# A change to a kernel

A Trainium2 kernel in Tile for eight cores. Each change is traced through the code before it is run; then its result is given, and at the end why.

## The inputs

From the reference program:

~~~python
kernel_name = 'mk_seq_preln_d1_jaxref_r4_1f2186'
~~~

The reference program's inputs, by name, type and shape, before any split over the cores:

~~~text
L0_attn_x: bfloat16 [1, 4096, 512]
L0_attn_A_log: bfloat16 [512, 16]
L0_attn_D: bfloat16 [512]
L0_attn_x_proj_w: bfloat16 [160, 512]
L0_attn_dt_proj_w: bfloat16 [512, 128]
L0_attn_dt_proj_b: bfloat16 [512]
L0_ffn_router_logits: bfloat16 [512, 8]
L0_ffn_gating_einsum: bfloat16 [8, 2, 512, 512]
L0_ffn_linear: bfloat16 [8, 512, 512]
L0_ffn_per_expert_scale: bfloat16 [8]
L0_ffn_router_scale: bfloat16 [512]
~~~

## The kernel

This version passes the check below. Lines that stand in the diff are not repeated here, as marked.

~~~python
import concourse.tile as tile
import concourse.bass as bass
from concourse import mybir
# ... lines 4 to 15 stand in the diff
        "L0_ffn_gating_einsum": (MESH, None, None, None),
    }
def kernel(tc, ins, outs):
    nc = tc.nc
# ... lines 20 to 300 stand in the diff
~~~

## The check

Each version is built for the chip and then run in the instruction-level simulator with its race detector on. The run must end, and the outputs must be finite and agree with the reference within bounds. A version can fail by a data race, a semaphore race, a deadlock, NaN or inf, wrong values, a read of memory that it has not written, or a refusal by the build. The simulator fills memory that was never written with NaN and refuses most reads of bytes that still belong to an earlier tile. Tile gives a tile its slot at its first write; tiles of one tag take their slots in the order in which the code first writes them, while other ready work may be reordered; a deadlock over slots is found when the kernel is built. The race detector takes semaphore waits and drains, with what follows from them, as order. Queue order serves between TensorE's matmuls and transposes, except in the row-tile case below; on another engine it does not order a compute instruction's write after an earlier compute instruction's read, whatever the distance. It also counts as data races, when nothing orders them, two engines on one PSUM bank and 32-partition quadrant, reads included; two matmuls from different row tiles of one tiling mode into one bank and quadrant; and two Pool instructions in which different Q7 cores both read or both write the same 16 partitions, the cores being counted from each operand's start partition. A wait on an engine's compute instruction covers its earlier compute instructions. Most reads of SBUF or PSUM bytes last written under another tensor's name are refused, padding included.

## Change 1, to the kernel above

~~~diff
--- before.py
+++ after.py
@@ -4,12 +4,15 @@
 from concourse.kernels.custom_comms.mesh import tile_mesh_allgather_device, tile_mesh_alltoall_device
 F32 = mybir.dt.float32
 BF = mybir.dt.bfloat16
-I32 = mybir.dt.int32
 OP = mybir.AluOpType
 AF = mybir.ActivationFunctionType
 AX = mybir.AxisListType
+ET = mybir.EngineType
 G = [list(range(8))]
 MESH = ("core_a", "core_b", "hbm")
+CH = [128, 128, 128, 128]
+NC = len(CH)
+BASE = [8 * sum(CH[:c]) for c in range(NC)]
 def input_shard_spec():
     return {
         "L0_attn_A_log": (MESH, None),
@@ -20,281 +23,441 @@
     x = ins["L0_attn_x"]
     out = outs[0]
     pid = nc.sync.partition_id()
-    with tc.sbuf_pool(name="w", bufs=1) as W, tc.sbuf_pool(name="per", bufs=1) as S:
-        pro_cm = tc.sbuf_pool(name="pro", bufs=1)
-        P = pro_cm.__enter__()
-        nhalf = S.tile([128, 1], F32, name="nhalf")
+    dld = [nc.dram_tensor(f"dld{c}", [64, 8, n], F32) for c, n in enumerate(CH)]
+    bcd = [nc.dram_tensor(f"bcd{c}", [32, 8, n], F32) for c, n in enumerate(CH)]
+    ogd = [nc.dram_tensor(f"ogd{c}", [n, 8, 512], BF) for c, n in enumerate(CH)]
+    with tc.sbuf_pool(name="w", bufs=1) as W, tc.sbuf_pool(name="sc", bufs=2) as A:
+        early_cm = tc.sbuf_pool(name="early", bufs=1)
+        E = early_cm.__enter__()
+        xb = W.tile([128, NC, 512], BF, name="xb")
+        wx = E.tile([128, 512], BF, name="wx")
+        wbc = E.tile([32, 512], BF, name="wbc")
+        wdt = E.tile([128, 4, 128], BF, name="wdt")
+        brow = W.tile([1, 8, 2, 64], BF, name="brow")
+        gl = E.tile([128, 8, 512], BF, name="gl")
+        dbc = W.tile([128, 512], BF, name="dbc")
+        alog = E.tile([8, 128], BF, name="alog")
+        rw = E.tile([128, 4, 8], BF, name="rw")
+        rs = E.tile([4, 128], BF, name="rs")
+        pes = W.tile([128, 8], BF, name="pes")
+        def ldx(c):
+            n = CH[c]
+            nc.sync.dma_start(out=xb[0:n, c, :], in_=x[0, bass.ds(pid * n + BASE[c], n), :])
+        nc.scalar.dma_start(out=wx[:], in_=ins["L0_attn_x_proj_w"][0:128, :])
+        nc.scalar.dma_start(out=wdt[:], in_=ins["L0_attn_dt_proj_w"].rearrange("(a p) r -> p a r", p=128))
+        ldx(0)
+        nc.sync.dma_start(out=wbc[:], in_=ins["L0_attn_x_proj_w"][128:160, :])
+        for k in range(2):
+            nc.sync.dma_start(out=brow[:, :, k, :], in_=ins["L0_attn_dt_proj_b"].rearrange("(o s d) -> o s d", o=1, s=8))
+        nc.sync.dma_start(out=gl[:], in_=ins["L0_ffn_gating_einsum"][0].rearrange("g (a p) f -> p (g a) f", p=128))
+        nc.sync.dma_start(out=alog[:], in_=ins["L0_attn_A_log"].rearrange("(j d) n -> j (d n)", j=8))
+        nc.sync.dma_start(out=dbc[:], in_=ins["L0_attn_D"][:].partition_broadcast(128))
+        for c in range(1, NC):
+            ldx(c)
+        nc.sync.dma_start(out=rw[:], in_=ins["L0_ffn_router_logits"].rearrange("(a p) e -> p a e", p=128))
+        nc.sync.dma_start(out=rs[:], in_=ins["L0_ffn_router_scale"].rearrange("(a p) -> a p", p=128))
+        nc.sync.dma_start(out=pes[:], in_=ins["L0_ffn_per_expert_scale"][:].partition_broadcast(128))
+        nhalf = W.tile([128, 1], F32, name="nhalf")
+        idb = W.tile([128, 128], BF, name="idb")
+        idf = W.tile([128, 128], F32, name="idf")
+        seld = W.tile([128, 8, 128], BF, name="seld")
+        idd = W.tile([128, 2, 128], BF, name="idd")
+        sel32 = W.tile([128, 4, 32], F32, name="sel32")
+        ones = W.tile([1, 128], BF, name="ones")
         nc.vector.memset(nhalf[:], -0.5)
-        def rsqrt(o, i, eps):
-            nc.vector.tensor_scalar(o, i, eps, None, OP.add)
-            nc.gpsimd.tensor_tensor(o, o, nhalf[:], OP.pow)
-        xb = P.tile([128, 4, 512], BF, name="xb")
-        for q in range(4):
-            nc.sync.dma_start(out=xb[:, q, :], in_=x[0, bass.ds(pid * 128 + q * 1024, 128), :])
-        wx = P.tile([128, 512], BF, name="wx")
-        wbc = P.tile([64, 512], BF, name="wbc")
-        wdt = P.tile([128, 4, 128], BF, name="wdt")
-        nc.scalar.dma_start(out=wx[:], in_=ins["L0_attn_x_proj_w"][0:128, :])
-        nc.scalar.dma_start(out=wbc[0:32, :], in_=ins["L0_attn_x_proj_w"][128:160, :])
-        nc.scalar.dma_start(out=wbc[32:64, :], in_=ins["L0_attn_x_proj_w"][128:160, :])
-        nc.scalar.dma_start(out=wdt[:], in_=ins["L0_attn_dt_proj_w"].rearrange("(a p) r -> p a r", p=128))
-        alog = P.tile([8, 128], BF, name="alog")
-        nc.scalar.dma_start(out=alog[:], in_=ins["L0_attn_A_log"].rearrange("(j d) n -> j (d n)", j=8))
-        bt = P.tile([8, 2, 64], BF, name="bt")
-        for k in range(2):
-            nc.scalar.dma_start(out=bt[:, k, :], in_=ins["L0_attn_dt_proj_b"].rearrange("(s d) -> s d", s=8))
-        gl = P.tile([128, 8, 512], BF, name="gl")
-        nc.sync.dma_start(out=gl[:], in_=ins["L0_ffn_gating_einsum"][0].rearrange("g (a p) f -> p (g a) f", p=128))
-        rw = P.tile([128, 4, 8], BF, name="rw")
-        nc.scalar.dma_start(out=rw[:], in_=ins["L0_ffn_router_logits"].rearrange("(a p) e -> p a e", p=128))
-        rs = P.tile([4, 128], BF, name="rs")
-        nc.scalar.dma_start(out=rs[:], in_=ins["L0_ffn_router_scale"].rearrange("(a p) -> a p", p=128))
-        dbc = P.tile([128, 512], BF, name="dbc")
-        nc.scalar.dma_start(out=dbc[:], in_=ins["L0_attn_D"][:].partition_broadcast(128))
-        pes = S.tile([128, 8], BF, name="pes")
-        nc.scalar.dma_start(out=pes[:], in_=ins["L0_ffn_per_expert_scale"][:].partition_broadcast(128))
-        lin = W.tile([128, 8, 4, 512], BF, name="lin")
-        for e in range(8):
-            nc.sync.dma_start(out=lin[:, e], in_=ins["L0_ffn_linear"][e].rearrange("(a p) f -> p a f", p=128))
-        idb = S.tile([128, 128], BF, name="idb")
-        idf = S.tile([128, 128], F32, name="idf")
-        seld = S.tile([128, 8, 128], BF, name="seld")
-        selb = S.tile([64, 2, 128], BF, name="selb")
-        idd = P.tile([128, 2, 128], BF, name="idd")
-        sel8 = S.tile([128, 8], F32, name="sel8")
-        if True:
-            C = P
-            it = C.tile([128, 128], F32, name="it")
-            t1 = C.tile([128, 1024], BF, name="t1")
-            kw = dict(allow_small_or_imprecise_dtypes=True)
-            nc.gpsimd.iota(it[:, 0:128], pattern=[[-1, 128]], base=0, channel_multiplier=1, **kw)
-            nc.vector.tensor_scalar(idf[:], it[:, 0:128], 0.0, None, OP.is_equal)
-            nc.vector.tensor_copy(idb[:], idf[:])
-            it2 = C.tile([128, 2, 2, 64], F32, name="it2")
-            nc.gpsimd.iota(it2[:], pattern=[[-64, 2], [0, 2], [-1, 64]], base=0, channel_multiplier=1, **kw)
-            nc.vector.tensor_scalar(idd[:], it2[:].rearrange("p a b c -> p a (b c)"), 0.0, None, OP.is_equal)
-            it3 = C.tile([128, 8, 8, 16], BF, name="it3")
+        nc.vector.memset(ones[:], 1.0)
+        kw = dict(allow_small_or_imprecise_dtypes=True)
+        it = E.tile([128, 128], F32, name="it")
+        nc.gpsimd.iota(it[:], pattern=[[-1, 128]], base=0, channel_multiplier=1, **kw)
+        nc.vector.tensor_scalar(idf[:], it[:], 0.0, None, OP.is_equal)
+        nc.vector.tensor_copy(idb[:], idf[:])
+        it2 = E.tile([128, 2, 2, 64], F32, name="it2")
+        nc.gpsimd.iota(it2[:], pattern=[[-64, 2], [0, 2], [-1, 64]], base=0, channel_multiplier=1, **kw)
+        nc.vector.tensor_scalar(idd[:], it2[:].rearrange("p a b c -> p a (b c)"), 0.0, None, OP.is_equal)
+        def consts():
+            t1 = E.tile([128, 1024], BF, name="t1")
+            it3 = E.tile([128, 8, 8, 16], BF, name="it3")
             nc.gpsimd.iota(it3[:], pattern=[[-8, 8], [-1, 8], [0, 16]], base=0, channel_multiplier=1, **kw)
             i3 = it3[:].rearrange("p a b c -> p (a b c)")
-            sd = seld[:].rearrange("p a b -> p (a b)")
             nc.vector.tensor_scalar(t1[:], i3, 0.0, None, OP.is_equal)
-            nc.vector.scalar_tensor_tensor(sd, i3, 64.0, t1[:], OP.is_equal, OP.add)
-            it4 = C.tile([64, 2, 8, 16], F32, name="it4")
-            nc.gpsimd.iota(it4[:], pattern=[[-16, 2], [0, 8], [-1, 16]], base=0, channel_multiplier=1, **kw)
-            i4 = it4[:].rearrange("p a b c -> p (a b c)")
-            nc.vector.tensor_scalar(t1[0:64, 0:256], i4, 0.0, None, OP.is_equal)
-            nc.vector.scalar_tensor_tensor(selb[:].rearrange("p a b -> p (a b)"), i4, 32.0, t1[0:64, 0:256], OP.is_equal, OP.add)
-            it5 = C.tile([128, 8], F32, name="it5")
-            nc.gpsimd.iota(it5[:], pattern=[[-16, 8]], base=0, channel_multiplier=1, **kw)
-            nc.vector.tensor_scalar(t1[:, 0:8], it5[:], 0.0, None, OP.is_ge)
-            nc.vector.scalar_tensor_tensor(sel8[:], it5[:], 15.0, t1[:, 0:8], OP.is_le, OP.mult)
-        wxT = P.tile([128, 4, 128], BF, name="wxT")
-        wbcT = P.tile([128, 4, 64], BF, name="wbcT")
-        wdtT = P.tile([128, 8, 2, 64], BF, name="wdtT")
-        asc = S.tile([128, 8], F32, name="asc")
-        bias = P.tile([128, 8], F32, name="bias")
-        rwf = S.tile([128, 4, 8], F32, name="rwf")
+            nc.vector.scalar_tensor_tensor(seld[:].rearrange("p a b -> p (a b)"), i3, 64.0, t1[:], OP.is_equal, OP.add)
+            it5 = E.tile([128, 4, 32], F32, name="it5")
+            t2 = E.tile([128, 128], F32, name="t2")
+            nc.gpsimd.iota(it5[:], pattern=[[128, 4], [-16, 32]], base=0, channel_multiplier=1, **kw)
+            i5 = it5[:].rearrange("p a b -> p (a b)")
+            nc.vector.tensor_scalar(t2[:], i5, 0.0, None, OP.is_ge)
+            nc.vector.scalar_tensor_tensor(sel32[:].rearrange("p a b -> p (a b)"), i5, 15.0, t2[:], OP.is_le, OP.mult)
+        wxT = W.tile([128, 4, 128], BF, name="wxT")
+        wbcT = W.tile([128, 4, 32], BF, name="wbcT")
+        wdtT = W.tile([128, 8, 2, 64], BF, name="wdtT")
+        asc = W.tile([128, 8], F32, name="asc")
+        rwf = W.tile([128, 4, 8], F32, name="rwf")
         wg = W.tile([128, 8, 4, 1024], BF, name="wg")
-        xd = S.tile([128, 4, 512], F32, name="xd")
-        recd = S.tile([128, 8, 512], BF, name="recd")
-        recu = S.tile([128, 8, 512], BF, name="recu")
-        recb = S.tile([64, 8, 512], BF, name="recb")
-        with tc.psum_pool(name="pps", bufs=1) as PP:
-            uh = P.tile([128, 4, 512], BF, name="uh")
-            ul = P.tile([128, 4, 512], BF, name="ul")
-            for q in range(4):
-                st = P.tile([128, 6], F32, name="st", bufs=4)
-                mv = P.tile([128, 2], F32, name="mv", bufs=4)
-                rstd = P.tile([128, 1], F32, name="rstd", bufs=4)
-                nc.vector.bn_stats(st[:], xb[:, q, :])
-                nc.vector.bn_aggr(mv[:], st[:])
-                rsqrt(rstd[:], mv[:, 1:2], 1e-5)
-                u = P.tile([128, 512], F32, name="u", bufs=2)
-                nc.vector.tensor_scalar(u[:], xb[:, q, :], mv[:, 0:1], rstd[:], OP.subtract, OP.mult)
-                nc.scalar.copy(uh[:, q, :], u[:])
-                nc.vector.tensor_sub(ul[:, q, :], u[:], uh[:, q, :])
-                nc.gpsimd.tensor_mul(xd[:, q, :], u[:], dbc[:])
-                nc.gpsimd.tensor_add(xd[:, q, :], xd[:, q, :], xb[:, q, :])
-            tp = PP.tile([128, 4, 128], BF, name="tp", bufs=2)
-            for a in range(4):
-                nc.tensor.transpose(tp[:, a, :], wx[:, a * 128:(a + 1) * 128], idb[:])
-            nc.scalar.copy(wxT[:], tp[:])
-            tp = PP.tile([128, 4, 128], BF, name="tp", bufs=2)
-            for a in range(4):
-                nc.tensor.transpose(tp[:, a, 0:64], wbc[:, a * 128:(a + 1) * 128], idb[0:64, 0:64])
-            nc.scalar.copy(wbcT[:], tp[:, :, 0:64])
-            tp = PP.tile([128, 4, 128], BF, name="tp", bufs=2)
-            for a in range(4):
-                nc.tensor.transpose(tp[:, a, :], wdt[:, a, :], idb[:])
-            for k in range(2):
-                nc.scalar.copy(wdtT[:, :, k, :], tp[:].rearrange("p a (s d) -> p (a s) d", s=2))
-            sm = PP.tile([128, 128], BF, name="sm")
-            nc.tensor.transpose(sm[:, 0:8], alog[:], idb[0:8, 0:8])
-            nc.tensor.transpose(sm[:, 16:24], bt[:].rearrange("p a b -> p (a b)"), idb[0:8, 0:8])
-            nc.tensor.transpose(sm[:, 32:36], rs[:], idb[0:4, 0:4])
-            nc.scalar.activation(asc[:], sm[:, 0:8], AF.Exp)
-            nc.vector.tensor_scalar(asc[:], asc[:], -1.0, None, OP.mult)
-            nc.vector.tensor_copy(bias[:], sm[:, 16:24])
-            rsT = P.tile([128, 4], F32, name="rsT")
-            nc.vector.tensor_scalar(rsT[:], sm[:, 32:36], float(512.0 ** -0.5), None, OP.mult)
-            for a in range(4):
-                nc.vector.tensor_scalar(rwf[:, a, :], rw[:, a, :], rsT[:, a:a + 1], None, OP.mult)
-            uT = P.tile([128, 4, 2, 512], BF, name="uT")
-            for a in range(4):
-                tpu = PP.tile([128, 2, 512], BF, name="tpu", bufs=2)
+        hlast = W.tile([128, 8], F32, name="hlast")
+        with tc.psum_pool(name="qps", bufs=1) as Q:
+            def bank(tag, shape, dt=F32):
+                return Q.tile(shape, dt, name=tag, bufs=2)
+            xds, recus, BCs = {}, {}, {}
+            def prologue(c):
+                n = CH[c]
+                st = A.tile([128, 6], F32, name="st")
+                mv = A.tile([128, 2], F32, name="mv")
+                rstd = A.tile([128, 1], F32, name="rstd")
+                xc = xb[0:n, c, :]
+                nc.vector.bn_stats(st[0:n], xc)
+                nc.vector.bn_aggr(mv[0:n], st[0:n])
+                nc.vector.tensor_scalar(rstd[0:n], mv[0:n, 1:2], 1e-5, None, OP.add)
+                nc.gpsimd.tensor_tensor(rstd[0:n], rstd[0:n], nhalf[0:n], OP.pow)
+                yield
+                u = A.tile([128, 512], F32, name="u", bufs=1)
+                uh = A.tile([128, 512], BF, name="uh", bufs=1)
+                ul = A.tile([128, 512], BF, name="ul", bufs=1)
+                nc.vector.tensor_scalar(u[0:n], xc, mv[0:n, 0:1], rstd[0:n], OP.subtract, OP.mult)
+                nc.scalar.copy(uh[0:n], u[0:n])
+                nc.vector.tensor_sub(ul[0:n], u[0:n], uh[0:n])
+                xd = A.tile([128, 512], F32, name="xd")
+                nc.gpsimd.tensor_mul(xd[0:n], u[0:n], dbc[0:n])
+                nc.gpsimd.tensor_add(xd[0:n], xd[0:n], xc)
+                xds[c] = xd
+                yield
+                uT = A.tile([128, 4, 2, n], BF, name="uT", bufs=1)
                 for k, src in enumerate((uh, ul)):
-                    for q in range(4):
-                        nc.tensor.transpose(tpu[:, k, q * 128:(q + 1) * 128], src[:, q, a * 128:(a + 1) * 128], idb[:])
-                nc.vector.tensor_copy(uT[:, a], tpu[:])
-            ps_r = PP.tile([128, 512], F32, name="psa", bufs=2)
-            ps_b = PP.tile([128, 512], F32, name="psa", bufs=2)
-            for a in range(4):
+                    tp = bank("gp", [128, 4, n], BF)
+                    for a in range(4):
+                        nc.tensor.transpose(tp[:, a, :], src[0:n, a * 128:(a + 1) * 128], idb[0:n, 0:n])
+                    if k:
+                        nc.vector.tensor_copy(uT[:, :, k, :], tp[:])
+                    else:
+                        nc.scalar.copy(uT[:, :, k, :], tp[:])
+                yield
+                ps_r = bank("up", [128, n])
+                ps_b = bank("up", [32, n])
+                for dst, w in ((ps_r, wxT), (ps_b, wbcT)):
+                    for k in range(2):
+                        for a in range(4):
+                            nc.tensor.matmul(dst[:], w[:, a, :], uT[:, a, k, :], start=(a + k == 0), stop=(a + k == 4))
+                drh = A.tile([128, n], BF, name="drh", bufs=1)
+                drl = A.tile([128, n], BF, name="drl", bufs=1)
+                nc.scalar.copy(drh[:], ps_r[:])
+                nc.vector.tensor_sub(drl[:], ps_r[:], drh[:])
+                paybc = A.tile([32, n], F32, name="paybc", bufs=1)
+                nc.scalar.copy(paybc[:], ps_b[:])
+                yield
+                sp = A.tile([128, 8, n], F32, name="sp", bufs=1)
+                payu = A.tile([128, 8, n], BF, name="payu", bufs=1)
+                for hf in range(2):
+                    ps = bank("gp", [128, 4, n])
+                    for i in range(4):
+                        s = 4 * hf + i
+                        nc.tensor.matmul(ps[:, i, :], brow[:, s].rearrange("p a b -> p (a b)"), ones[:, 0:n], start=True, stop=False)
+                        lw = wdtT[:, s].rearrange("p a b -> p (a b)")
+                        nc.tensor.matmul(ps[:, i, :], lw, drh[:], start=False, stop=False)
+                        nc.tensor.matmul(ps[:, i, :], lw, drl[:], start=False, stop=True)
+                    nc.scalar.activation(sp[:, 4 * hf:4 * hf + 4, :], ps[:], AF.Softplus)
+                for hf in range(2):
+                    pu = bank("up", [128, 4, n])
+                    for i in range(4):
+                        s = 4 * hf + i
+                        for k in range(2):
+                            nc.tensor.matmul(pu[:, i, :], idd[:, s % 2, :], uT[:, s // 2, k, :], start=(k == 0), stop=(k == 1))
+                    sl = slice(4 * hf, 4 * hf + 4)
+                    nc.vector.tensor_mul(payu[0:64, sl, :], sp[0:64, sl, :], pu[0:64])
+                    nc.vector.tensor_mul(sp[64:128, sl, :], sp[64:128, sl, :], pu[64:128])
+                tile_mesh_alltoall_device(tc, dld[c][:], sp[0:64], replica_groups=G)
+                yield
+                nc.scalar.copy(payu[64:128], sp[64:128])
+                nc.vector.tensor_sub(payu[64:128], sp[64:128], payu[64:128])
+                recu = A.tile([128, 8, n], BF, name="recu")
+                tile_mesh_allgather_device(tc, bcd[c][:], paybc[:], "R p f -> S p R f", replica_groups=G)
+                tile_mesh_alltoall_device(tc, recu[:], payu[:], replica_groups=G)
+                recus[c] = recu
+                yield
+            def ldbc(c):
+                T = 8 * CH[c]
+                r = []
                 for k in range(2):
-                    nc.tensor.matmul(ps_r[:], wxT[:, a, :], uT[:, a, k, :], start=(a + k == 0), stop=(a + k == 4))
-            for a in range(4):
+                    t = A.tile([128, T], F32, name="Bq" if k == 0 else "Cq")
+                    nc.sync.dma_start(out=t[:], in_=bcd[c][16 * k:16 * k + 16].rearrange("p r t -> p (r t)").unsqueeze(0).broadcast_to([8, 16, T]))
+                    r.append(t)
+                BCs[c] = r
+            def wprep():
+                tp = bank("gp", [128, 4, 128], BF)
+                for a in range(4):
+                    nc.tensor.transpose(tp[:, a, :], wx[:, a * 128:(a + 1) * 128], idb[:])
+                nc.scalar.copy(wxT[:], tp[:])
+                tp = bank("gp", [128, 4, 128], BF)
+                for a in range(4):
+                    nc.tensor.transpose(tp[:, a, :], wdt[:, a, :], idb[:])
                 for k in range(2):
-                    nc.tensor.matmul(ps_b[0:64, :], wbcT[:, a, :], uT[:, a, k, :], start=(a + k == 0), stop=(a + k == 4))
-            drh = P.tile([128, 512], BF, name="drh")
-            drl = P.tile([128, 512], BF, name="drl")
-            nc.scalar.copy(drh[:], ps_r[:])
-            nc.vector.tensor_sub(drl[:], ps_r[:], drh[:])
-            paybc = P.tile([64, 512], BF, name="paybc")
-            nc.scalar.copy(paybc[:], ps_b[0:64, :])
-            nc.vector.tensor_sub(paybc[32:64, :], ps_b[32:64, :], paybc[32:64, :])
-            payd = P.tile([128, 8, 512], BF, name="payd", tag="pay", bufs=2)
-            payu = P.tile([128, 8, 512], BF, name="payu", tag="pay", bufs=2)
-            for s in range(8):
-                delta = P.tile([128, 512], F32, name="delta", bufs=2)
-                duf = P.tile([128, 512], F32, name="duf", bufs=2)
-                ps = PP.tile([128, 512], F32, name="psa", bufs=2)
-                lw = wdtT[:, s].rearrange("p a b -> p (a b)")
-                nc.tensor.matmul(ps[:], lw, drh[:], start=True, stop=False)
-                nc.tensor.matmul(ps[:], lw, drl[:], start=False, stop=True)
-                nc.scalar.activation(delta[:], ps[:], AF.Softplus, bias=bias[:, s:s + 1])
-                nc.scalar.copy(payd[:, s, :], delta[:])
-                nc.gpsimd.tensor_sub(payd[64:128, s, :], delta[64:128, :], payd[64:128, s, :])
-                pu = PP.tile([128, 512], F32, name="pu", bufs=1)
-                for k in range(2):
-                    nc.tensor.matmul(pu[:], idd[:, s % 2, :], uT[:, s // 2, k, :], start=(k == 0), stop=(k == 1))
-                nc.vector.tensor_mul(duf[:], delta[:], pu[:])
-                nc.vector.tensor_copy(payu[:, s, :], duf[:])
-                nc.vector.tensor_sub(payu[64:128, s, :], duf[64:128, :], payu[64:128, s, :])
-            tile_mesh_alltoall_device(tc, recd[:], payd[:], replica_groups=G)
-            tile_mesh_alltoall_device(tc, recu[:], payu[:], replica_groups=G)
-            tile_mesh_allgather_device(tc, recb[:], paybc[:], "R p f -> S p R f", replica_groups=G)
-            wgT = P.tile([128, 4, 1024], BF, name="wgT", tag="pay", bufs=2)
-            for a in range(4):
-                tpu = PP.tile([128, 2, 512], BF, name="tpu", bufs=2)
+                    nc.vector.tensor_copy(wdtT[:, :, k, :], tp[:].rearrange("p a (s d) -> p (a s) d", s=2))
+                tp = bank("up", [128, 4, 32], BF)
+                for a in range(4):
+                    nc.tensor.transpose(tp[:, a, :], wbc[:, a * 128:(a + 1) * 128], idb[0:32, 0:32])
+                nc.scalar.copy(wbcT[:], tp[:])
+            def wprep2():
+                sm = bank("up", [128, 64], BF)
+                nc.tensor.transpose(sm[:, 0:8], alog[:], idb[0:8, 0:8])
+                nc.tensor.transpose(sm[:, 32:36], rs[:], idb[0:4, 0:4])
+                nc.scalar.activation(asc[:], sm[:, 0:8], AF.Exp)
+                nc.vector.tensor_scalar(asc[:], asc[:], -1.0, None, OP.mult)
+                rsT = E.tile([128, 4], F32, name="rsT")
+                nc.vector.tensor_scalar(rsT[:], sm[:, 32:36], float(512.0 ** -0.5), None, OP.mult)
+                for a in range(4):
+                    nc.vector.tensor_scalar(rwf[:, a, :], rw[:, a, :], rsT[:, a:a + 1], None, OP.mult)
+            wgT = E.tile([128, 4, 1024], BF, name="wgT")
+            def wgate(a):
+                tpu = Q.tile([128, 2, 512], BF, name="du")
                 for m in range(8):
                     nc.tensor.transpose(tpu[:, m // 4, (m % 4) * 128:(m % 4 + 1) * 128], gl[:, m, a * 128:(a + 1) * 128], idb[:])
                 nc.vector.tensor_copy(wgT[:, a, :], tpu[:].rearrange("p a b -> p (a b)"))
-            tile_mesh_allgather_device(tc, wg[:].rearrange("p r a h -> p r (a h)"), wgT[:].rearrange("p a h -> p (a h)"),
-                                       "R p f -> S p R f", replica_groups=G)
-        pro_cm.__exit__(None, None, None)
-        with tc.sbuf_pool(name="sc", bufs=2) as A, tc.psum_pool(name="qps", bufs=1) as Q:
-            hlast = S.tile([128, 8], F32, name="hlast")
-            yrs = {}
-            def scan(q):
-                Bq = A.tile([128, 1024], F32, name="Bq", bufs=1)
-                Cq = A.tile([128, 1024], F32, name="Cq", bufs=1)
-                for k, dst in enumerate((Bq, Cq)):
-                    for g in range(2):
-                        ps = Q.tile([128, 512], F32, name="dl", bufs=2)
-                        nc.tensor.matmul(ps[:], selb[:, k, :], recb[:, 4 * g:4 * g + 4, q * 128:(q + 1) * 128], start=True, stop=True)
-                        nc.scalar.copy(dst[:, g * 512:(g + 1) * 512], ps[:])
-                yps = Q.tile([128, 8, 64], F32, name="yps", bufs=1)
-                for j in range(8):
-                    dA = A.tile([128, 1024], F32, name="dA")
-                    du = Q.tile([128, 1024], F32, name="du", bufs=1)
-                    for g in range(2):
-                        ps = Q.tile([128, 512], F32, name="dl", bufs=2)
-                        nc.tensor.matmul(ps[:], seld[:, j, :], recd[:, 4 * g:4 * g + 4, q * 128:(q + 1) * 128], start=True, stop=True)
-                        nc.scalar.activation(dA[:, g * 512:(g + 1) * 512], ps[:], AF.Exp, scale=asc[:, j:j + 1])
-                        nc.tensor.matmul(du[:, g * 512:(g + 1) * 512], seld[:, j, :], recu[:, 4 * g:4 * g + 4, q * 128:(q + 1) * 128], start=True, stop=True)
-                    dbu = A.tile([128, 1024], F32, name="dbu")
-                    nc.vector.tensor_mul(dbu[:], du[:], Bq[:])
-                    h = A.tile([128, 1024], F32, name="h")
-                    nc.vector.tensor_tensor_scan(h[:], dA[:], dbu[:], 0.0 if q == 0 else hlast[:, j:j + 1], OP.mult, OP.add)
-                    nc.gpsimd.tensor_copy(hlast[:, j:j + 1], h[:, 1023:1024])
-                    nc.gpsimd.tensor_mul(h[:], h[:], Cq[:])
-                    for b in range(8):
-                        nc.tensor.matmul(yps[:, b, j * 8:(j + 1) * 8], h[:, b * 128:(b + 1) * 128], sel8[:], start=True, stop=True, skip_group_check=True)
-                ysb = A.tile([128, 8, 64], F32, name="ysb", bufs=1)
-                nc.scalar.copy(ysb[:], yps[:])
-                yr = A.tile([128, 8, 64], F32, name="yr")
-                tile_mesh_alltoall_device(tc, yr[:], ysb[:], replica_groups=G)
-                yrs[q] = yr
-            def moe(q):
-                yr = yrs[q]
+                tile_mesh_allgather_device(tc, wg[:, :, a, :], wgT[:, a, :], "R p f -> S p R f", replica_groups=G, stream="w")
+            steps = [(c, j) for c in range(NC) for j in range(8)]
+            X, Y, DU, yps, yrs = {}, {}, {}, {}, {}
+            def ld(s):
+                if s >= len(steps):
+                    return
+                c, j = steps[s]
+                T = 8 * CH[c]
+                if j == 0:
+                    ldbc(c)
+                X[s] = A.tile([128, T], F32, name="X", bufs=5)
+                nc.sync.dma_start(out=X[s][:], in_=dld[c][8 * j:8 * j + 8].rearrange("p r t -> p (r t)").unsqueeze(1).broadcast_to([8, 16, T]))
+            def duB(s):
+                if s >= len(steps):
+                    return
+                c, j = steps[s]
+                n = CH[c]
+                DU[s] = Q.tile([128, 8 * n], F32, name="du")
+                for g in range(2):
+                    nc.tensor.matmul(DU[s][:, g * 4 * n:(g + 1) * 4 * n], seld[:, j, :], recus[c][:, 4 * g:4 * g + 4, :], start=True, stop=True)
+            def ex(s):
+                if s >= len(steps):
+                    return
+                c, j = steps[s]
+                nc.scalar.activation(X[s][:], X[s][:], AF.Exp, scale=asc[:, j:j + 1])
+            def db(s):
+                if s >= len(steps):
+                    return
+                c, j = steps[s]
+                Y[s] = A.tile([128, 8 * CH[c]], F32, name="Y", bufs=3)
+                nc.vector.tensor_mul(Y[s][:], DU[s][:], BCs[c][0][:])
+            def sc(s):
+                c, j = steps[s]
+                T = 8 * CH[c]
+                nc.vector.tensor_tensor_scan(Y[s][:], X[s][:], Y[s][:], 0.0 if c == 0 else hlast[:, j:j + 1], OP.mult, OP.add)
+                if c < NC - 1:
+                    nc.scalar.copy(hlast[:, j:j + 1], Y[s][:, T - 1:T])
+            def pm(s):
+                c, j = steps[s]
+                nc.gpsimd.tensor_mul(X[s][:], Y[s][:], BCs[c][1][:])
+            def ns(s):
+                if s < 0:
+                    return
+                c, j = steps[s]
+                n = CH[c]
+                if j == 0:
+                    yps[c] = Q.tile([128, 2, 2 * n], F32, name="y")
+                for g in range(4):
+                    nc.tensor.matmul(yps[c][32 * g:32 * g + 32, j // 4, :], sel32[:, j % 4, :], X[s][:, g * 2 * n:(g + 1) * 2 * n],
+                                     start=(j % 4 == 0), stop=(j % 4 == 3), tile_position=(0, 32 * g), skip_group_check=True)
+            M = {}
+            def post(c):
+                n = CH[c]
+                ysb = A.tile([128, 2, 2 * n], F32, name="u2T", bufs=1)
+                nc.scalar.copy(ysb[:], yps[c][:])
+                yT = bank("gp", [128, 2, 2, 128])
+                for jh in range(2):
+                    for tb in range(2):
+                        nc.tensor.transpose(yT[0:n, jh, tb, :], ysb[:, jh, tb * n:(tb + 1) * n], idf[:])
+                yt = A.tile([128, 8, 64], F32, name="yt", bufs=1)
+                for jh in range(2):
+                    nc.scalar.copy(yt[0:n, :, jh * 32:(jh + 1) * 32].rearrange("p (g t) c -> p t g c", t=2),
+                                   yT[0:n, jh].rearrange("p t (g c) -> p t g c", g=4))
+                yr = A.tile([128, 8, 64], F32, name="yr", bufs=1)
+                tile_mesh_alltoall_device(tc, yr[0:n], yt[0:n], replica_groups=G)
+                yield
+                yield
                 x1 = A.tile([128, 512], F32, name="x1")
-                nc.vector.tensor_add(x1[:], yr[:].rearrange("p a b -> p (a b)"), xd[:, q, :])
                 st = A.tile([128, 6], F32, name="st")
                 mv = A.tile([128, 2], F32, name="mv")
                 rstd = A.tile([128, 1], F32, name="rstd")
                 r2 = A.tile([128, 1], F32, name="r2")
-                nc.vector.bn_stats(st[:], x1[:])
-                nc.vector.bn_aggr(mv[:], st[:])
-                rsqrt(rstd[:], mv[:, 1:2], 1e-5)
-                nc.vector.tensor_mul(r2[:], mv[:, 1:2], rstd[:])
-                nc.vector.tensor_mul(r2[:], r2[:], rstd[:])
-                rsqrt(r2[:], r2[:], 1e-6)
-                u2 = A.tile([128, 512], F32, name="u2", bufs=1)
-                nc.vector.tensor_scalar(u2[:], x1[:], mv[:, 0:1], rstd[:], OP.subtract, OP.mult)
-                tps = Q.tile([128, 4, 128], F32, name="mp", bufs=3)
-                for a in range(4):
-                    nc.tensor.transpose(tps[:, a, :], u2[:, a * 128:(a + 1) * 128], idf[:])
-                u2T = A.tile([128, 4, 128], F32, name="u2T", bufs=1)
-                u2b = A.tile([128, 4, 128], BF, name="u2b")
+                nc.vector.tensor_add(x1[0:n], yr[0:n].rearrange("p a b -> p (a b)"), xds[c][0:n])
+                nc.vector.bn_stats(st[0:n], x1[0:n])
+                nc.vector.bn_aggr(mv[0:n], st[0:n])
+                nc.vector.tensor_scalar(rstd[0:n], mv[0:n, 1:2], 1e-5, None, OP.add)
+                nc.gpsimd.tensor_tensor(rstd[0:n], rstd[0:n], nhalf[0:n], OP.pow)
+                yield
+                u2 = A.tile([128, 512], F32, name="u", bufs=1)
+                nc.vector.tensor_scalar(u2[0:n], x1[0:n], mv[0:n, 0:1], rstd[0:n], OP.subtract, OP.mult)
+                nc.vector.tensor_mul(r2[0:n], mv[0:n, 1:2], rstd[0:n])
+                nc.vector.tensor_mul(r2[0:n], r2[0:n], rstd[0:n])
+                nc.vector.tensor_scalar(r2[0:n], r2[0:n], 1e-6, None, OP.add)
+                nc.gpsimd.tensor_tensor(r2[0:n], r2[0:n], nhalf[0:n], OP.pow)
+                tps = bank("gp", [128, 4, n])
+                for a in range(4):
+                    nc.tensor.transpose(tps[:, a, :], u2[0:n, a * 128:(a + 1) * 128], idf[0:n, 0:n])
+                u2T = A.tile([128, 4, n], F32, name="u2T", bufs=1)
+                u2b = A.tile([128, 4, n], BF, name="u2b")
                 nc.scalar.copy(u2T[:], tps[:])
-                nc.vector.tensor_copy(u2b[:], u2T[:])
-                lps = Q.tile([128, 8], F32, name="mp", bufs=3)
-                for a in range(4):
-                    nc.tensor.matmul(lps[:], u2T[:, a, :], rwf[:, a, :], start=(a == 0), stop=(a == 3))
+                nc.scalar.copy(u2b[:], tps[:])
+                yield
+                lps = bank("up", [128, 8])
+                for a in range(4):
+                    nc.tensor.matmul(lps[0:n], u2T[:, a, :], rwf[:, a, :], start=(a == 0), stop=(a == 3))
                 lg = A.tile([128, 16], F32, name="lg")
                 mx = A.tile([128, 8], F32, name="mx")
                 nm = A.tile([128, 1], F32, name="nm")
                 rep = A.tile([128, 16], F32, name="rep")
-                ex = A.tile([128, 8], F32, name="ex")
+                exx = A.tile([128, 8], F32, name="exx")
                 wt = A.tile([128, 8], F32, name="wt")
                 sm = A.tile([128, 1], F32, name="sm")
-                nc.vector.memset(lg[:, 8:16], -3e38)
-                nc.vector.tensor_scalar(lg[:, 0:8], lps[:], r2[:], None, OP.mult)
-                nc.vector.max(mx[:], lg[:, 0:8])
-                nc.vector.tensor_scalar(nm[:], mx[:, 0:1], -1.0, None, OP.mult)
-                nc.vector.memset(mx[:, 2:8], -3e38)
-                nc.vector.match_replace(rep[:], mx[:], lg[:], 3e38)
-                nc.scalar.activation(ex[:], lg[:, 0:8], AF.Exp, bias=nm[:])
-                nc.vector.tensor_tensor(wt[:], rep[:, 0:8], lg[:, 0:8], OP.not_equal)
-                nc.vector.tensor_mul(wt[:], wt[:], ex[:])
-                nc.vector.reduce_sum(sm[:], wt[:], axis=AX.X)
-                nc.vector.reciprocal(sm[:], sm[:])
-                nc.vector.scalar_tensor_tensor(wt[:], wt[:], sm[:], pes[:], OP.mult, OP.mult)
-                for e in range(8):
-                    gp = Q.tile([128, 4, 128], F32, name="mp", bufs=3)
-                    up = Q.tile([128, 4, 128], F32, name="mp", bufs=3)
-                    for k, dst in enumerate((gp, up)):
-                        for m in range(4):
-                            for a in range(4):
-                                c = k * 512 + m * 128
-                                nc.tensor.matmul(dst[:, m, :], wg[:, e, a, c:c + 128], u2b[:, a, :], start=(a == 0), stop=(a == 3))
-                    ge = A.tile([128, 512], BF, name="ge")
-                    ac = A.tile([128, 4, 128], BF, name="ac")
-                    nc.scalar.activation(ge[:], gp[:].rearrange("p a b -> p (a b)"), AF.Gelu_apprx_tanh)
-                    nc.vector.tensor_mul(ac[:].rearrange("p a b -> p (a b)"), up[:].rearrange("p a b -> p (a b)"), ge[:])
-                    op = Q.tile([128, 512], F32, name="mp", bufs=3)
-                    for m in range(4):
-                        nc.tensor.matmul(op[:], ac[:, m, :], lin[:, e, m, :], start=(m == 0), stop=(m == 3))
-                    nc.vector.scalar_tensor_tensor(x1[:], op[:], wt[:, e:e + 1], x1[:], OP.mult, OP.add)
-                ob = A.tile([128, 512], BF, name="ob")
-                nc.vector.tensor_copy(ob[:], x1[:])
-                og = A.tile([128, 8, 512], BF, name="og", bufs=1)
-                tile_mesh_allgather_device(tc, og[:], ob[:], "R p f -> S p R f", replica_groups=G)
-                nc.sync.dma_start(out=out[0, q * 1024:(q + 1) * 1024, :].rearrange("(r p) f -> p r f", p=128), in_=og[:])
-            scan(0)
-            scan(1)
-            moe(0)
-            scan(2)
-            moe(1)
-            scan(3)
-            moe(2)
-            moe(3)
+                nc.vector.memset(lg[0:n, 8:16], -3e38)
+                nc.vector.tensor_scalar(lg[0:n, 0:8], lps[0:n], r2[0:n], None, OP.mult)
+                nc.vector.max(mx[0:n], lg[0:n, 0:8])
+                nc.vector.tensor_scalar(nm[0:n], mx[0:n, 0:1], -1.0, None, OP.mult)
+                nc.vector.memset(mx[0:n, 2:8], -3e38)
+                nc.vector.match_replace(rep[0:n], mx[0:n], lg[0:n], 3e38)
+                nc.scalar.activation(exx[0:n], lg[0:n, 0:8], AF.Exp, bias=nm[0:n])
+                nc.vector.tensor_tensor(wt[0:n], rep[0:n, 0:8], lg[0:n, 0:8], OP.not_equal)
+                nc.vector.tensor_mul(wt[0:n], wt[0:n], exx[0:n])
+                nc.vector.reduce_sum(sm[0:n], wt[0:n], axis=AX.X)
+                nc.vector.reciprocal(sm[0:n], sm[0:n])
+                nc.vector.scalar_tensor_tensor(wt[0:n], wt[0:n], sm[0:n], pes[0:n], OP.mult, OP.mult)
+                wtp = bank("up", [8, n])
+                nc.tensor.transpose(wtp[:], wt[0:n], idf[0:n, 0:n])
+                wT = A.tile([8, n], BF, name="wT", bufs=1)
+                nc.vector.tensor_copy(wT[:], wtp[:])
+                wb = A.tile([128, 8, n], BF, name="wb")
+                for hf in range(2):
+                    wbp = bank("up", [128, 4, n])
+                    for i in range(4):
+                        e = 4 * hf + i
+                        nc.tensor.matmul(wbp[:, i, :], idb[0:8, e:e + 1].broadcast_to([8, 128]), wT[:], start=True, stop=True)
+                    nc.scalar.copy(wb[:, 4 * hf:4 * hf + 4, :], wbp[:])
+                M[c] = dict(x1=x1, u2b=u2b, wb=wb)
+                experts.extend((c, e) for e in range(8))
+                yield
+            experts, GU, ACT_ = [], {}, {}
+            def uw(k):
+                c, e = k
+                m = M[c]
+                n = CH[c]
+                t = A.tile([128, 4, n], BF, name="u2w", bufs=3)
+                nc.gpsimd.tensor_mul(t[:], m["u2b"][:], m["wb"][:, e:e + 1, :].broadcast_to([128, 4, n]))
+                m[e] = t
+            def gu(k):
+                c, e = k
+                m = M[c]
+                n = CH[c]
+                gp = bank("gp", [128, 4, n])
+                up = bank("up", [128, 4, n])
+                for kk, (dst, src) in enumerate(((gp, m["u2b"]), (up, m[e]))):
+                    for h in range(4):
+                        for a in range(4):
+                            o = kk * 512 + h * 128
+                            nc.tensor.matmul(dst[:, h, :], wg[:, e, a, o:o + 128], src[:, a, :], start=(a == 0), stop=(a == 3))
+                GU[k] = (gp, up)
+            def act(k):
+                c, e = k
+                n = CH[c]
+                gp, up = GU.pop(k)
+                ge = A.tile([128, 4, n], BF, name="ge")
+                ub = A.tile([128, 4, n], BF, name="ub")
+                nc.scalar.activation(ge[:], gp[:], AF.Gelu_apprx_tanh)
+                nc.scalar.copy(ub[:], up[:])
+                ACT_[k] = (ge, ub)
+            def mul(k):
+                c, e = k
+                n = CH[c]
+                ge, ub = ACT_.pop(k)
+                ac = A.tile([128, 4, n], BF, name="ac")
+                nc.vector.tensor_mul(ac[:], ub[:], ge[:])
+                ACT_[k] = ac
+            def dn(k):
+                c, e = k
+                n = CH[c]
+                ac = ACT_.pop(k)
+                if e == 0:
+                    M[c]["acc"] = Q.tile([128, 512], F32, name="acc")
+                acc = M[c]["acc"]
+                for h in range(4):
+                    nc.tensor.matmul(acc[0:n], ac[:, h, :], lin[:, e, h, :], start=(e == 0 and h == 0), stop=(e == 7 and h == 3), skip_group_check=True)
+                if e == 7:
+                    ob = A.tile([128, 512], BF, name="ob", bufs=1)
+                    nc.vector.tensor_add(ob[0:n], acc[0:n], M[c]["x1"][0:n])
+                    tile_mesh_allgather_device(tc, ogd[c][:], ob[0:n], "R p f -> S p R f", replica_groups=G)
+                    nc.sync.dma_start(out=out[0, BASE[c]:BASE[c] + 8 * n, :].rearrange("(r p) f -> p r f", p=n), in_=ogd[c][:])
+            p0 = prologue(0)
+            next(p0)
+            next(p0)
+            wprep()
+            for _ in p0:
+                pass
+            consts()
+            wprep2()
+            for a in range(4):
+                wgate(a)
+            early_cm.__exit__(None, None, None)
+            lin_cm = tc.sbuf_pool(name="lin", bufs=1, reuse_waits="tile")
+            L = lin_cm.__enter__()
+            lin = L.tile([128, 8, 4, 512], BF, name="lin")
+            for s in range(3):
+                ld(s)
+            for e in range(8):
+                nc.scalar.dma_start(out=lin[:, e], in_=ins["L0_ffn_linear"][e].rearrange("(a p) f -> p a f", p=128))
+            man = tc.manual_schedule(engines={ET.PE, ET.Activation, ET.DVE, ET.Pool, ET.SP})
+            man.__enter__()
+            tasks = []
+            def run_tasks():
+                for t in list(tasks):
+                    if next(t, "end") == "end":
+                        tasks.remove(t)
+            ex(0)
+            duB(0)
+            db(0)
+            NS = len(steps)
+            pend, cur, s = [], [], 0
+            while True:
+                scanning = s < NS
+                if not scanning and not (tasks or experts or cur or pend):
+                    break
+                even = s % 2 == 0
+                if even:
+                    pend, cur = cur, experts[:2]
+                    del experts[:2]
+                    if scanning:
+                        ex(s + 1)
+                        ex(s + 2)
+                    for k in pend:
+                        mul(k)
+                    if pend:
+                        dn(pend[0])
+                    for k in cur:
+                        uw(k)
+                if not even and len(cur) > 1:
+                    gu(cur[1])
+                if not even and len(pend) > 1:
+                    dn(pend[1])
+                if scanning:
+                    duB(s + 1)
+                    ns(s - 1)
+                    sc(s)
+                    pm(s)
+                    db(s + 1)
+                elif s == NS:
+                    ns(s - 1)
+                if even and cur:
+                    gu(cur[0])
+                if not even:
+                    for k in cur:
+                        act(k)
+                if s % 8 == 0 and 8 <= s <= NS:
+                    tasks.append(post(s // 8 - 1))
+                if s % 8 == 0 and s // 8 + 1 < NC and scanning:
+                    tasks.append(prologue(s // 8 + 1))
+                run_tasks()
+                ld(s + 3)
+                s += 1
+            man.__exit__(None, None, None)
+            lin_cm.__exit__(None, None, None)
~~~

### Trace

**Step 1. Hunks in order.**
- Header: `I32` goes; `ET`, `CH`, `NC`, `BASE` come in. With `CH` four times 128, `BASE` is 0, 1024, 2048, 3072.
- Body, buffers: the receive tiles `recd` and `recb` become DRAM tensors `dld`, `bcd`; the output gather goes to `ogd`. Pools are `W`, `A`, `E` (closed early), then `L` for `lin`.
- Body, prologue: one generator per chunk; the bias enters through a K=1 matmul with `brow`; new `sel32`, `ones`.
- Body, scan: `X` (5 slots), `Y` (3), `du`, `y`; ScalarE carries `hlast`.
- Body, experts: routing weights multiply the up input (`u2w`); the sum over experts stays in PSUM `acc`.
- Body, order: `tc.manual_schedule` over five engines, with a software-pipelined loop.

**Step 2. PSUM space.** `gp` 2 banks, `up` 2, `du` `[128, 1024]` F32 2, `y` `[128, 2, 256]` F32 1, `acc` 1. The sum is 8, exactly all banks. `wgate` reuses tag `du` with a 2 KiB tile, which adds nothing.

**Step 3. SBUF in bytes, small tiles counted at 32.** `W`: 4096+2048+1024+32+32+256+512+2048+512+512+256+1024+256+2048+32+128+65536+32 = 80384. `A`: `u/uh/ul` 4096, `xd` 4096, `uT` 2048, `drh/drl/paybc` 1024, `sp` 4096, `payu` 2048, `recu` 4096, `Bq/Cq` 16384, `X` 20480, `Y` 12288, `u2T/yt/yr` 6144, `x1` 4096, `u2b` 2048, `wT` 256, `wb` 4096, `u2w` 3072, `ge/ub/ac` 6144, `ob` 1024, small tiles 832: 98368. `lin` is 32768. The total is 211520. The Trainium skill's SBUF page gives about 208 KiB usable, about 212,800, so about 1,300 remain. `E` needs about 26.7 KB and is gone before `L` opens. Whether the mesh helpers allocate SBUF is not visible.

**Step 4. Layout of the scan.** `X` is read from `dld[c][8j:8j+8]` broadcast to `[8,16,T]`, so partition p is channel p//16, state p%16. `seld` maps row 8j+b and row 64+8j+b to partitions 16b..16b+15, the same order, and adds the high and low parts of `recu`. `Bq`, `Cq` broadcast `[16, T]` eight times, again state = p%16. `asc[p, j]` comes from `alog` in `(d n)` order. All agree.

**Step 5. Reduction and unpacking.** `it5` is p + 128a − 16b; it lies in 0..15 only for b = 8a + p//16, so `sel32[:, j%4]` writes row 8(j%4)+p//16 of each 32-row column tile g. Column block g covers ranks 2g and 2g+1. The transpose of `ysb[:, jh, tb*n:...]` gives last index 32g+c, and the `yt` view `(g t)` with t=2 restores rank 2g+t, channel 32jh+c. Does the start at j=4 spoil the j//4=0 half of the bank? `first_mm` clears bits, not data, and that half is finished. The four column tiles sit in different quadrants.

**Step 6. Prologue matmuls.** The loop over k is now outside a: `start` holds only at (0,0), `stop` at k=1, a=3, the last. Groups in `ps`, `pu`, `gp` are opened and finished one after another inside a bank. `brow[:, s]` is `[1,128]`, `ones[:, 0:n]` is `[1,128]`; the K=1 matmul and the K=128 ones are not two row tiles of one tiling mode. `payu` high rows use `sp[0:64]`; the in-place product touches only `sp[64:128]`, so the `dld` payload is intact.

**Step 7. Trips of the loop.** At s=0 `prologue(1)` enters; stages fall at s=0..5, with `dld` at s=4, `recu` and `bcd` at s=5. `ld(8)` is at s=5 after `run_tasks`, `ex(8)` at s=6, `duB(8)` at s=7. The producers precede. `prologue(2)` from s=8 meets `ld(16)` at s=13 in the same way. At s=32, `ns(31)` runs by the `elif`, `post(3)` is appended, and `cur` from s=30 keeps the loop alive. `ns(8)` at s=9 follows the `ysb` copy at s=8, so one `y` slot serves.

**Step 8. X, Y, du slots.** `ld(s+3)` reuses the slot of step s−2, whose last reader `ns(s-2)` is at s−1. `Y[s+1]` reuses `Y[s-2]`, finished by `pm(s-2)` and the `hlast` copy. `duB(s+1)` follows `db(s)`. No cycle.

**Step 9. gp and up under fixed order.** At even s `gu(cur[0])` holds one slot of each until `act` at s+1. Can a task ask for two at once? The stages that hold two `up` tiles (`ps_r`, `ps_b`) always fall at odd s, after `act`. Even stages use tiles one at a time: at s=20 `lps`, `wtp`, two `wbp`, then `ps` and `pu` twice. With slots taken from the free pool the second slot circulates and `gu(cur[1])` at s=21 finds it free.

**Step 10. xd, two slots.** `xd[0]` is read by `x1` in `post(0)` at s=10. `prologue(2)` writes `xd[2]` at s=9, while `xd[1]` is live. So Pool must stop at s=9 until DVE reaches the add of s=10. Does DVE need Pool work behind that stop? Before the add DVE has `u`, `ul` (need the pow of s=8), `sc(10)`, `db(11)`: `Y[11]` needs `pm(8)`, `duB(11)` needs `db(10)`. `yr` was sent at s=8. At s=17/18 the same holds: `mul` needs `act` of s=17, fed by `uw` of s=16; `gu(cur[0])` needs the later `uw`, but PE issues `duB(19)` before it. With order kept per engine, this is a stall and no cycle; only a single order over all engines would make it one, and the manual schedule's code is not printed.

**Step 11. Other slots.** `x1[c]` lives from 8c+10 to 8c+23, the second successor starts at 8c+26. `u2b` ends at 8c+21 against 8c+27, `wb` at 8c+20 against 8c+28. `acc` of the next chunk opens one step after the `ob` add. `ac`, `ge`, `ub` pairs fit two slots.

**Step 12. Operands and DRAM.** No Pool instruction touches PSUM; DVE instructions have one PSUM input; Pool operands start at partition 0. The step-0 weights from `idb` give row e of `wT`. The DRAM tensors are distinct per chunk, so none is rewritten; the read after the gather depends on helper code and on tracking that is left out. Weighting in BF16 adds rounding of bf16 size only.

**Step 13. Weighing.** No certain fault was found. The riskiest access is the write of `xd[2]`; the add `xds[c][0:n]`, reachable by DVE without Pool, closes it. The remaining doubts are a build-time slot deadlock there, the SBUF margin of about 1,300 bytes and ordering through DRAM. The forecast is a pass.

Verdict before the run: it passes the check (chance of passing: 66 in 100).

### Result

The version passed the check.

## Why change 1 passed

A near version deadlocked:

~~~text
concourse.bass_interp.DeadlockException: Deadlock detected!
Tile u_782 (needed by I-783, InstTensorScalarPtr from kernel.py::293) is waiting for a slot of tag 'u' (without tag= or offset=, a tile's tag is its name) of pool 'sc' (bufs=1); all of that tag's slots are held by u_723.
If the tiles on a line above must be live at the same time, raise bufs= for their tag or give some of them another tag.
Core 0, ins I-784, InstTensorTensor from kernel.py::294 deadlocked waiting for instruction I-783, InstTensorScalarPtr from kernel.py::293 to start in instruction I-784
[cut]
~~~

From that version to this one:

~~~diff
--- before.py
+++ after.py
@@ -116,4 +116,8 @@
                 nc.scalar.copy(uh[0:n], u[0:n])
                 nc.vector.tensor_sub(ul[0:n], u[0:n], uh[0:n])
+                xd = A.tile([128, 512], F32, name="xd")
+                nc.gpsimd.tensor_mul(xd[0:n], u[0:n], dbc[0:n])
+                nc.gpsimd.tensor_add(xd[0:n], xd[0:n], xc)
+                xds[c] = xd
                 yield
                 uT = A.tile([128, 4, 2, n], BF, name="uT", bufs=1)
@@ -168,9 +172,4 @@
                 tile_mesh_alltoall_device(tc, recu[:], payu[:], replica_groups=G)
                 recus[c] = recu
-                yield
-                xd = A.tile([128, 512], F32, name="xd")
-                nc.gpsimd.tensor_mul(xd[0:n], u[0:n], dbc[0:n])
-                nc.gpsimd.tensor_add(xd[0:n], xd[0:n], xc)
-                xds[c] = xd
                 yield
             def ldbc(c):
@@ -425,6 +424,4 @@
                     break
                 even = s % 2 == 0
-                if scanning:
-                    ld(s + 3)
                 if even:
                     pend, cur = cur, experts[:2]
@@ -461,4 +458,5 @@
                     tasks.append(prologue(s // 8 + 1))
                 run_tasks()
+                ld(s + 3)
                 s += 1
             man.__exit__(None, None, None)
~~~

The place where the near version stopped is tag `u`, with one slot. Both `u = A.tile([128, 512], F32, name="u", bufs=1)` in `prologue` and `u2 = A.tile([128, 512], F32, name="u", bufs=1)` in `post` use it. `prologue(2)` takes it at s=9; `post(0)` asks for it at s=11.

Here `nc.gpsimd.tensor_mul(xd[0:n], u[0:n], dbc[0:n])` stands in the stage that writes `u`, at s=9. No later stage reads `u`, so the slot is free without any work issued after s=11. `u2` is last read by the transposes of s=11, and the next `u` comes at s=17.

The near version had that multiply in a stage after `recus[c] = recu`, at s=14. `u` then stayed live while DVE met `u2` at s=11. In issue order Pool had the `r2` pow of s=11 ahead of the multiply, and that pow waits for DVE work behind `u2`: a cycle.

The message names tag `u`, held by `u_723`, wanted by I-783 at line 293, with I-784 at line 294 behind it. Counted through the diffs, those lines of the near version are the `u2` write and the first `r2` product; `u_723` is then the `u` of `prologue(2)`, the only other tile of the tag live at the first `u2`. The message shows that the slot is held; that a tile is released only after all its accesses is Tile's rule, and the stages come from the code.

The other difference moves `ld(s + 3)` behind `run_tasks()`. It touches tags `X`, `Bq` and `Cq`, so it plays no part in the wait on `u`; it puts the read of `bcd[1]` by `ld(8)` at s=5 after the gather of the same step.

On a chip. No chip run of this version is shown, and a pass in the simulator leaves that open.

The trace in hindsight. The forecast was right, but the decisive risk was not examined. Step 10 came nearest: it tested the `xd` slots at s=9 and s=10 correctly, yet passed over tag `u`, which the same multiply must release before `u2` at s=11. Step 11, "Other slots", omits it too, so step 13 ranks `xd[2]` as riskiest while the near run broke on `u`.

The recounted sums 80384, 98368 and 211520, the margin of about 1,300 and the stage numbers of steps 7 to 11 hold.

Step 3 left open what the mesh helpers allocate, step 12 the ordering through DRAM, and step 10 the manual schedule's order. The pass settles these for the build and simulator only. Step 9 assumed slots come from a free pool.

To carry over. When generators with different stage offsets share a one-slot tag under a manual schedule, list each tile's last reader and check that it is issued before the other generator's first write. Search by tag name, since `u2` here hides under "u".
